# Sigmoid cross-attention, compressed-KV causal self-attention and top-one expert feed-forward layer

A Trainium2 kernel in Tile, and a series of changes to it. Each change is traced through the code, then its result is given.

The loop over 49 context chunks of 512 keys streams ctxT and ctxN by DMA, splits float32 operands into a high and a low F32R half with split, and multiplies the halves with three matmuls in mm3. kp_mm forms the projected keys, scores applies a sigmoid, and av accumulates into the PSUM tiles acc[0] and acc[1], while prepare splits later weights and spills all of them but wv to DRAM. After the loop come the value projection, causal self-attention over rows in halves of 128, and an eight-expert feed-forward in which a one-hot mask keeps one expert per token. Tiles that share a tag share its bufs slots, and a tile takes its slot only once an earlier holder's accesses are over. Tile derives the semaphores from recorded tile accesses, and in_order adds edges that keep each listed engine in program order.

## The inputs

The reference program's inputs, by name, type and shape:

~~~text
x: float32 [1, 256, 512]
ctx_1024: float32 [1, 25088, 512]
L0_xattn_Wq: float32 [128, 512]
L0_xattn_bq: float32 [128]
L0_xattn_Wk: float32 [128, 512]
L0_xattn_bk: float32 [128]
L0_xattn_Wv: float32 [512, 512]
L0_xattn_bv: float32 [512]
L0_attn_W_kv_down: float32 [512, 128]
L0_attn_W_k_up: float32 [128, 512]
L0_attn_W_v_up: float32 [128, 512]
L0_attn_W_q: float32 [512, 512]
L0_attn_W_q_rope: float32 [512, 32]
L0_attn_W_k_rope: float32 [128, 32]
L0_attn_W_o: float32 [512, 512]
L0_ffn_gate_w: float32 [8, 512]
L0_ffn_wg: float32 [8, 512, 128]
L0_ffn_wu: float32 [8, 512, 128]
L0_ffn_wd: float32 [8, 128, 512]
~~~

## The kernel

This version passes the check below.

~~~python
import math
from contextlib import ExitStack
import numpy as np
import concourse.bass as bass
import concourse.tile as tile
from concourse import mybir
from concourse.masks import make_identity
from concourse._compat import with_exitstack
F32 = mybir.dt.float32
F32R = mybir.dt.float32r
BF16 = mybir.dt.bfloat16
AF = mybir.ActivationFunctionType
ALU = mybir.AluOpType
AX = mybir.AxisListType
PSUM = bass.MemoryType.PSUM
DRAM = bass.MemoryType.DRAM
P = 128
T = 256
D = 512
KD = D // P
NKEY = 25088
CK = 512
NCH = NKEY // CK
NT = CK // P
E = 8
NH = 16
LAG = 2
MASKED = -3.0e38
def in_order(tc):
    last = {}
    why = mybir.DependencyInfo(mybir.DependencyClass.NoSync, mybir.DependencyReason.DATA)
    engines = (mybir.EngineType.PE, mybir.EngineType.Activation, mybir.EngineType.DVE, mybir.EngineType.Pool)
    for i in list(tc.nc.cur_bb.bb.instructions):
        if i.engine not in engines:
            continue
        if i.engine in last:
            tc.add_manual_dep(i, last[i.engine], why, reason="in_order")
        last[i.engine] = i.name
@with_exitstack
def body(ctx, tc, a, out, nch=NCH):
    nc = tc.nc
    mm = nc.tensor.matmul
    copy, vcopy, tt2 = nc.scalar.copy, nc.vector.tensor_copy, nc.vector.tensor_tensor
    sb = ctx.enter_context(tc.tile_pool(name="sb", bufs=1))
    psum = ctx.enter_context(tc.tile_pool(name="psum", bufs=1, space=PSUM))
    dram = ctx.enter_context(tc.tile_pool(name="dram", bufs=1, space=DRAM))
    def f(t):
        return t.bitcast(F32)
    def split(hi, lo, src, eng=nc.vector):
        copy(hi, src)
        eng.tensor_tensor(lo, src, f(hi), ALU.subtract)
    def mm3(ps, ahi, alo, bhi, blo, first, last):
        mm(ps, lhsT=ahi, rhs=bhi, start=first, stop=False)
        mm(ps, lhsT=ahi, rhs=blo, start=False, stop=False)
        mm(ps, lhsT=alo, rhs=bhi, start=False, stop=last)
    def pair(name, shape, tag=None, bufs=1):
        return [sb.tile(shape, F32R, tag=f"{tag or name}{i}", name=f"{name}_{i}", bufs=bufs) for i in range(2)]
    def bank(name):
        return psum.tile([P, D], F32, tag="b", name=name, bufs=6)
    def tmp(name):
        return sb.tile([P, D], F32, tag="tmp", name=name, bufs=2)
    def toks(t):
        return slice(t * P, (t + 1) * P)
    ident = sb.tile([P, P], F32, name="ident")
    make_identity(nc, ident)
    half = sb.tile([P, 1], F32, name="half")
    nc.gpsimd.memset(half, -0.5)
    ones = sb.tile([P, 1], F32, name="ones")
    nc.gpsimd.memset(ones, 1.0)
    x_sb = [sb.tile([P, D], F32, tag=f"x{t}", name=f"x_sb{t}") for t in range(2)]
    bq = sb.tile([P, 1], F32, name="bq")
    bk = sb.tile([P, 1], F32, name="bk")
    bv = sb.tile([P, D], F32, name="bv")
    rows = sb.tile([P, 2], F32, name="rows")
    zacc = sb.tile([P, 2, T], F32, name="zacc")
    nc.vector.memset(zacc, 0.0)
    wv = pair("wv", [P, KD * D], "wvo")
    plain = {"wkvd": D, "wqr": 4 * 64, "wkr": 64, "wku": D, "wvu": D, "wq2": KD * D, "gate": KD * E}
    pw = {n: sb.tile([P, w], F32, name=n) for n, w in plain.items()}
    trig = pw["trig"] = sb.tile([64, T], F32, name="trig")
    plain = list(pw)
    spill = {n: dram.tile([P, 2 * w], F32, name=f"sp_{n}") for n, w in (("wo", KD * D), ("gu", E * 2 * D), ("dn", E * D))}
    todo = [("wv", at, None, at) for at in range(0, KD * D, D)]
    todo += [("gu", at, 2 * D, at // (2 * D) * 4 * D + at % (2 * D)) for at in range(0, E * 2 * D, D)]
    todo += [("dn", at, D, 2 * at) for at in range(0, E * D, D)]
    todo += [("wo", at, KD * D, at) for at in range(0, KD * D, D)]
    mask = sb.tile([P, P], F32, name="mask")
    nc.gpsimd.memset(mask, 0.0)
    nc.gpsimd.affine_select(out=mask, in_=mask, compare_op=ALU.is_ge, fill=MASKED, base=0, pattern=[[-1, P]],
                            channel_multiplier=1)
    identr = sb.tile([P, P], F32R, name="identr")
    vcopy(identr, ident)
    iota8 = sb.tile([P, E], F32, name="iota8")
    nc.gpsimd.iota(iota8, pattern=[[1, E]], base=-E, channel_multiplier=0, allow_small_or_imprecise_dtypes=True)
    def layernorm(xn, x, tag):
        n = range(len(x))
        s6 = [sb.tile([P, nc.vector.BN_STATS_DIM], F32, tag="s6", name=f"s6{tag}{i}", bufs=2) for i in n]
        mv = [sb.tile([P, 2], F32, tag="mv", name=f"mv{tag}{i}", bufs=2) for i in n]
        rs = [sb.tile([P, 1], F32, tag="rs", name=f"rs{tag}{i}", bufs=2) for i in n]
        for i in n:
            nc.vector.bn_stats(s6[i], x[i])
            nc.vector.bn_aggr(mv[i], s6[i])
            nc.vector.tensor_scalar(rs[i], mv[i][:, 1:2], 1e-5, None, ALU.add)
            nc.gpsimd.tensor_tensor(rs[i], rs[i], half, ALU.pow)
        for i in n:
            nc.vector.tensor_scalar(xn[i], x[i], mv[i][:, 0:1], rs[i], ALU.subtract, ALU.mult)
    def transposed(ps, src):
        for j in range(KD):
            nc.tensor.transpose(ps[:, toks(j)], src[:, toks(j)], ident)
        return ps.rearrange("p (j t) -> p j t", j=KD)
    rT, rN, sT, sN, kp, zz = {}, {}, {}, {}, {}, {}
    def load_T(c, cut=1):
        rT[c] = sb.tile([P, KD, CK], F32, tag="rT", name=f"rT{c}", bufs=2)
        for j in range(0, KD, KD // cut):
            s = slice(j, j + KD // cut)
            nc.sync.dma_start(rT[c][:, s, :], a["ctxT"][c, :, s, :])
    def load_N(c):
        rN[c] = sb.tile([P, NT, D], F32, tag="rN", name=f"rN{c}", bufs=2)
        nc.sync.dma_start(rN[c], a["ctxN"][c])
    def split_T(c, blocks=(slice(0, KD),), eng=nc.vector):
        if c not in sT:
            sT[c] = [sb.tile([P, KD, CK], F32R, tag=f"T{i}", name=f"T{i}_{c}", bufs=2 - i) for i in range(2)]
        for s in blocks:
            split(sT[c][0][:, s, :], sT[c][1][:, s, :], rT[c][:, s, :], eng)
    def split_N(c, blocks=(slice(0, NT),)):
        if c not in sN:
            sN[c] = pair(f"N{c}", [P, NT, D], "N", 2)
        for s in blocks:
            split(sN[c][0][:, s, :], sN[c][1][:, s, :], rN[c][:, s, :])
    def kp_mm(c, blocks=range(KD)):
        th, tl = sT[c]
        if c not in kp:
            kp[c] = bank(f"kp_ps{c}")
        ps = kp[c]
        for j in blocks:
            mm3(ps, wk[0][:, toks(j)], wk[1][:, toks(j)], th[:, j, :], tl[:, j, :], j == 0, j == KD - 1)
    def kp_out(c):
        ps, kp[c] = kp[c], pair(f"kp{c}", [P, CK], "kp", 2)
        nc.scalar.activation(kp[c][0], ps, AF.Identity, bias=bk)
        nc.vector.scalar_tensor_tensor(kp[c][1], ps, bk, f(kp[c][0]), ALU.add, ALU.subtract)
    def scores(c, p):
        ps = bank(f"sc{c}_{p}").rearrange("p (i t) -> p i t", i=2)
        for i in range(2):
            t = toks(2 * p + i)
            mm3(ps[:, i, :], kp[c][0][:, t], kp[c][1][:, t], qp[0], qp[1], True, True)
        z = sb.tile([P, 2, T], F32, tag="z", name=f"z{c}_{p}", bufs=2)
        nc.scalar.activation(z, ps, AF.Sigmoid, scale=1.0 / math.sqrt(128.0))
        zz[c, p] = pair(f"z{c}_{p}", [P, 2, T], "z", 2 * LAG)
        tt2(zacc, zacc, z, ALU.add)
        split(*zz[c, p], z)
    def av(c, t, q):
        zh, zl = zz[c, t // 2]
        nh, nl = sN[c]
        mm3(acc[q], zh[:, t % 2, toks(q)], zl[:, t % 2, toks(q)], nh[:, t, :], nl[:, t, :],
            c == 0 and t == 0, c == nch - 1 and t == NT - 1)
    def prepare(n):
        for _ in range(min(n, len(todo))):
            name, at, apart, to = todo.pop(0)
            r = sb.tile([P, D], F32, tag="wr", name=f"r_{name}{at}", bufs=2)
            nc.sync.dma_start(r, a[name][:, at:at + D])
            if name == "wv":
                split(wv[0][:, at:at + D], wv[1][:, at:at + D], r)
                continue
            hl = pair(f"w_{name}{at}", [P, D], "w", 2)
            split(*hl, r)
            for i in range(2):
                nc.sync.dma_start(spill[name][:, to + i * apart:to + i * apart + D], f(hl[i]))
    def load_split(n, tag):
        r = sb.tile([P, D], F32, tag="wr", name=f"{n}_r", bufs=2)
        nc.sync.dma_start(r, a[n])
        return r, pair(n, [P, D], tag)
    wk_r, wk = load_split("wk", "wk")
    for t in range(2):
        nc.sync.dma_start(x_sb[t], a["x"][:, t, :])
    wq_r, wq = load_split("wq", "at")
    load_T(0, 4)
    nc.sync.dma_start(bq, a["bq"])
    nc.sync.dma_start(bk, a["bk"])
    load_T(1, 2)
    load_N(0)
    load_T(2)
    load_N(1)
    nc.sync.dma_start(bv, a["bv"])
    acc = [psum.tile([P, D], F32, tag=f"acc{q}", name=f"acc{q}") for q in range(2)]
    xh, xl = pair("xa", [P, KD, T], "oh")
    xn = [tmp(f"xa{tt}") for tt in range(2)]
    warm = sb.tile([P, 1], F32, name="warm")
    nc.scalar.activation(warm, half, AF.Sigmoid)
    split(*wk, wk_r, nc.gpsimd)
    layernorm(xn, x_sb, "a")
    split(*wq, wq_r, nc.gpsimd)
    xps = [transposed(bank(f"xa_ps{tt}"), xn[tt]) for tt in range(2)]
    for j in range(2):
        split_T(0, [j])
        split(xh[:, :, toks(j)], xl[:, :, toks(j)], xps[j])
    split_T(0, [2, 3], nc.gpsimd)
    kp_mm(0, [0, 1])
    qp = pair("qp", [P, T])
    ps = bank("qp_ps")[:, :T]
    for j in range(KD):
        mm3(ps, wq[0][:, toks(j)], wq[1][:, toks(j)], xh[:, j, :], xl[:, j, :], j == 0, j == KD - 1)
    kp_mm(0, [2, 3])
    nc.scalar.activation(qp[0], ps, AF.Identity, bias=bq)
    split_T(1, [0, 1])
    nc.vector.scalar_tensor_tensor(qp[1], ps, bq, f(qp[0]), ALU.add, ALU.subtract)
    kp_out(0)
    split_T(1, [2, 3])
    kp_mm(1, [0, 1])
    scores(0, 0)
    scores(0, 1)
    split_N(0, range(NT))
    kp_mm(1, [2, 3])
    per = -(-len(todo) // max(1, nch - 5))
    late = []
    for c in range(nch):
        nx = c + 1 < nch
        now = (0, 1) if c < nch - LAG else (0,)
        if c >= nch - LAG:
            late += [(c, t) for t in range(NT)]
        if c + 3 < nch:
            load_T(c + 3)
        if c + 2 < nch:
            load_N(c + 2)
        if nx:
            if c:
                kp_mm(c + 1)
                split_N(c + 1)
            kp_out(c + 1)
        if c >= 2:
            prepare(per)
        if c + 2 < nch:
            split_T(c + 2)
        if not c:
            split_N(1)
        for t in range(NT):
            for q in now:
                av(c, t, q)
            if nx and t in (1, 2):
                scores(c + 1, t - 1)
        if c >= 4 and plain:
            n = plain.pop()
            nc.sync.dma_start(pw[n], a[n])
    prepare(len(todo))
    nc.scalar.activation(warm, half, AF.Exp)
    zs = tmp("zs")[:, :T]
    tt2(zs, zacc[:, 0, :], zacc[:, 1, :], ALU.add)
    ps = bank("rows_ps")
    for tt in range(2):
        mm(ps[:, tt:tt + 1], lhsT=zs[:, toks(tt)], rhs=ones, start=True, stop=True)
    vcopy(rows, ps[:, 0:2])
    for tt in range(2):
        nc.vector.scalar_tensor_tensor(x_sb[tt], bv, rows[:, tt:tt + 1], x_sb[tt], ALU.mult, ALU.add)
    x1 = [sb.tile([P, D], F32, name=f"x1{t}") for t in range(2)]
    x2 = [None, None]
    xT = [sb.tile([P, KD, P], F32, tag=f"xT{t}", name=f"xT{t}") for t in range(2)]
    yT = [None, None]
    oh, ol = pair("o", [P, KD, T], "oh")
    xn = [None, None]
    kbd = [sb.tile([P, 2, 4, T], F32, tag="rT", name=f"kbd{i}", bufs=2) for i in range(2)]
    for i in range(2):
        nc.gpsimd.memset(kbd[i], 0.0)
    kr = sb.tile([32, T], F32, name="kr")
    rm = [pair(f"rm{tt}", [P, P * (tt + 1)]) for tt in range(2)]
    sums = sb.tile([P, 2, NH], F32, name="sums")
    gu, dn = [None] * E, [None] * E
    def load_gu(e, tag, bufs):
        gu[e] = sb.tile([P, 2, 2 * D], F32R, tag=tag, name=f"gu{e}", bufs=bufs)
        nc.sync.dma_start(f(gu[e]), spill["gu"][:, e * 4 * D:(e + 1) * 4 * D].rearrange("p (i w) -> p i w", i=2))
    def load_dn(e, tag, bufs):
        dn[e] = pair(f"dn{e}", [P, D], tag, bufs)
        for i in range(2):
            nc.sync.dma_start(f(dn[e][i]), spill["dn"][:, (2 * e + i) * D:(2 * e + i + 1) * D])
    for e, (tag, bufs) in enumerate((("T0", 2), ("T0", 2), ("T1", 1), ("rN", 2), ("rN", 2))):
        load_gu(e, tag, bufs)
    for e, tag in enumerate(("w", "w", "kp", "kp")):
        load_dn(e, tag, 2)
    def O1(tt):
        o = tmp(f"o{tt}")
        copy(o, acc[tt])
        return o
    def O2(tt, o):
        split(oh[:, :, toks(tt)], ol[:, :, toks(tt)], transposed(bank(f"o_ps{tt}"), o))
    def V(tt):
        ps = bank(f"v_ps{tt}")
        for j in range(KD):
            w = slice(j * D, (j + 1) * D)
            mm3(ps, oh[:, j, toks(tt)], ol[:, j, toks(tt)], wv[0][:, w], wv[1][:, w], j == 0, j == KD - 1)
        return ps
    def N1(tt, ps):
        tt2(x1[tt], ps, x_sb[tt], ALU.add)
        xn[tt] = tmp(f"xb{tt}")
        layernorm([xn[tt]], [x1[tt]], f"b{tt}")
    def X(tt):
        copy(xT[tt], transposed(bank(f"xb_ps{tt}"), xn[tt]))
    def prod(ps, tt, w):
        for j in range(KD):
            mm(ps, lhsT=w(j), rhs=xT[tt][:, j, :], start=j == 0, stop=j == KD - 1)
    def rotated(n, dst, ps, tt):
        c = sb.tile([32, P], F32, tag="rc", name=f"rc{n}{tt}")
        s = sb.tile([32, P], F32, tag="rsn", name=f"rsn{n}{tt}")
        tt2(c, ps[0:32], trig[0:32, toks(tt)], ALU.mult)
        tt2(s, ps[32:64], trig[32:64, toks(tt)], ALU.mult)
        tt2(dst, c, s, ALU.add)
    ckv, qr = [None] * 2, [None] * 2
    def CKV(tt):
        ps = bank(f"ckv_ps{tt}")[:, 0:P]
        prod(ps, tt, lambda j: pw["wkvd"][:, toks(j)])
        ckv[tt] = sb.tile([P, P], F32, name=f"ckv{tt}")
        copy(ckv[tt], ps)
    def QR(tt):
        ps = bank(f"qr_ps{tt}")[0:64, 0:P]
        prod(ps, tt, lambda j: pw["wqr"][:, 64 * j:64 * (j + 1)])
        qr[tt] = sb.tile([32, P], F32, name=f"qr{tt}")
        rotated("q", qr[tt], ps, tt)
    def KR(tt):
        ps = bank(f"kr_ps{tt}")[0:64, 0:P]
        mm(ps, lhsT=pw["wkr"], rhs=ckv[tt], start=True, stop=True)
        rotated("k", kr[:, toks(tt)], ps, tt)
    def K(tt):
        for h in range(2):
            ps = bank(f"k_ps{tt}{h}")[:, :2 * P].rearrange("p (g t) -> p g t", g=2)
            for g in range(2):
                mm(ps[:, g, :], lhsT=pw["wku"][:, toks(2 * h + g)], rhs=ckv[tt], start=True, stop=True)
            for j in range(4):
                r = slice(32 * j, 32 * j + 32)
                (vcopy if h else copy)(kbd[h][r, :, j, toks(tt)], ps[r])
    def VS(tt):
        ps = bank(f"vs_ps{tt}")
        mm(ps, lhsT=ckv[tt], rhs=pw["wvu"], start=True, stop=True)
        copy(vs[:, tt, :], ps)
    qps = [None, None]
    def Q(tt, g):
        if g == 0:
            qps[tt] = bank(f"q_ps{tt}").rearrange("p (g t) -> p g t", g=KD)
        prod(qps[tt][:, g, :], tt, lambda j: pw["wq2"][:, j * D + g * P:j * D + (g + 1) * P])
        if g == KD - 1:
            copy(qs[:, tt], qps[tt])
    def RM(tt):
        nk = P * (tt + 1)
        ps = bank(f"rm_ps{tt}")[:, :nk]
        mm(ps, lhsT=qr[tt], rhs=kr[:, :nk], start=True, stop=True)
        r = tmp(f"rm{tt}")[:, :nk]
        tt2(r[:, tt * P:], ps[:, tt * P:], mask, ALU.add)
        if tt:
            vcopy(r[:, :P], ps[:, :P])
        split(*rm[tt], r)
    pv = [None, None]
    pr, pt = {}, {}
    def heads(tt, u):
        return (u, 0, 4) if tt == 0 else (u // 2, 2 * (u % 2), 2)
    def S(tt, u):
        g, h0, n = heads(tt, u)
        nk = P * (tt + 1)
        p3 = bank(f"s{tt}_{u}").rearrange("p (h k) -> p h k", h=n)
        mm(p3, lhsT=qs[:, tt, g, :], rhs=kbd[g // 2][:, g % 2, h0:h0 + n, :nk], start=True, stop=False)
        for i in range(2):
            mm(p3, lhsT=identr, rhs=rm[tt][i][:, None, :].broadcast_to([P, n, nk]), start=False, stop=i == 1)
        mx = sb.tile([P, 4], F32, tag="mx", name=f"mx{tt}_{u}", bufs=4)
        nc.vector.tensor_reduce(mx[:, :n], p3, AX.X, ALU.max)
        nc.vector.tensor_scalar(mx[:, :n], mx[:, :n], -0.125, None, ALU.mult)
        pr[tt, u] = sb.tile([P, D], F32, tag="wr", name=f"pr{tt}_{u}", bufs=2).rearrange("p (h k) -> p h k", h=n)
        for i in range(n):
            h = 4 * g + h0 + i
            nc.scalar.activation(pr[tt, u][:, i, :], p3[:, i, :], AF.Exp, bias=mx[:, i:i + 1], scale=0.125,
                                 accum_out=sums[:, tt, h:h + 1])
    def PT(tt, u):
        n = heads(tt, u)[2]
        ps = bank(f"pt{tt}_{u}")
        for i in range(n):
            for kt in range(tt + 1):
                nc.tensor.transpose(ps[:, toks(i * (tt + 1) + kt)], pr[tt, u][:, i, toks(kt)], ident)
        pt[tt, u] = sb.tile([P, D], F32, tag="z", name=f"pt{tt}_{u}", bufs=2)
        vcopy(pt[tt, u], ps)
    def PV(tt, u):
        g, h0, n = heads(tt, u)
        if u == 0:
            pv[tt] = psum.tile([P, KD, P], F32, tag=f"acc{tt}", name=f"pv{tt}")
        for i in range(n):
            r = slice(32 * (h0 + i), 32 * (h0 + i + 1))
            for kt in range(tt + 1):
                mm(pv[tt][r, g, :], lhsT=vs[:, kt, g * P + r.start:g * P + r.stop],
                   rhs=pt[tt, u][:, toks(i * (tt + 1) + kt)], start=kt == 0, stop=kt == tt)
    rT2, att = [None] * 2, [None] * 2
    def R(tt):
        r = sb.tile([P, NH], F32, tag="r", name=f"r{tt}")
        nc.vector.reciprocal(r, sums[:, tt, :])
        rx = tmp(f"rx{tt}")
        vcopy(rx.rearrange("p (h d) -> p h d", h=NH), r[:, :, None].broadcast_to([P, NH, 32]))
        ps = transposed(bank(f"r_ps{tt}"), rx)
        rT2[tt] = tmp(f"rT{tt}").rearrange("p (g t) -> p g t", g=KD)
        copy(rT2[tt], ps)
    def AT(tt):
        at = tmp(f"at{tt}").rearrange("p (g t) -> p g t", g=KD)
        tt2(at, pv[tt], rT2[tt], ALU.mult)
        att[tt] = [t.rearrange("p (g t) -> p g t", g=KD) for t in pair(f"at{tt}", [P, D], "at")]
        split(*att[tt], at)
    def WO(tt):
        ps = bank(f"wo_ps{tt}")
        for g in range(KD):
            w = slice(g * D, (g + 1) * D)
            mm3(ps, att[tt][0][:, g, :], att[tt][1][:, g, :], wo[0][:, w], wo[1][:, w], g == 0, g == KD - 1)
        x2[tt] = sb.tile([P, D], F32, tag=f"x{tt}", name=f"x2{tt}")
        tt2(x2[tt], ps, x1[tt], ALU.add)
        xn[tt] = tmp(f"xc{tt}")
        layernorm([xn[tt]], [x2[tt]], f"c{tt}")
    def Y(tt):
        ps = transposed(bank(f"xc_ps{tt}"), xn[tt])
        split(yhl[0][:, :, toks(tt)], yhl[1][:, :, toks(tt)], ps)
        yT[tt] = sb.tile([P, KD, P], F32, tag=f"xT{tt}", name=f"yT{tt}")
        copy(yT[tt], ps)
    hot = [None, None]
    def LG(tt):
        ps = bank(f"lg_ps{tt}")[:, 0:E]
        for j in range(KD):
            mm(ps, lhsT=yT[tt][:, j, :], rhs=pw["gate"][:, j * E:(j + 1) * E], start=j == 0, stop=j == KD - 1)
        lg = sb.tile([P, E], F32, tag="lg", name=f"lg{tt}")
        m1 = sb.tile([P, 1], F32, tag="m1", name=f"m1{tt}")
        vcopy(lg, ps)
        nc.vector.tensor_reduce(m1, lg, AX.X, ALU.max)
        nc.vector.scalar_tensor_tensor(lg, lg, m1, iota8, ALU.is_ge, ALU.mult)
        nc.vector.tensor_reduce(m1, lg, AX.X, ALU.min)
        hot[tt] = sb.tile([P, E], F32, name=f"hot{tt}")
        nc.vector.tensor_scalar(hot[tt], iota8, m1, None, ALU.is_equal)
    fo = [None, None]
    gps, inter = {}, {}
    def GU(tt, e, i):
        if i == 0:
            gps[tt, e] = bank(f"gu{tt}_{e}").rearrange("p (e w) -> p e w", e=2)
        w = gu[e + i]
        for j in range(KD):
            s = slice(2 * j * P, 2 * (j + 1) * P)
            mm3(gps[tt, e][:, i, :], yhl[0][:, j, toks(tt)], yhl[1][:, j, toks(tt)], w[:, 0, s], w[:, 1, s],
                j == 0, j == KD - 1)
        if i == 0:
            return
        p4 = gps[tt, e].rearrange("p e (i d) -> p e i d", i=2)
        b = e // 2 % 2
        r, q = ft[:, 0, b], ft[:, 1, b]
        nc.scalar.activation(r, p4[:, :, 0, :], AF.Relu)
        nc.vector.scalar_tensor_tensor(q, p4[:, :, 0, :], 0.0, f(r), ALU.max, ALU.mult)
        for k in range(2):
            nc.vector.scalar_tensor_tensor(q[:, k, :], p4[:, k, 1, :], hot[tt][:, e + k:e + k + 1], f(q[:, k, :]),
                                           ALU.mult, ALU.mult)
    def IT(tt, e):
        b = e // 2 % 2
        ps = bank(f"it{tt}_{e}")[:, :2 * P].rearrange("p (e t) -> p e t", e=2)
        for k in range(2):
            nc.tensor.transpose(ps[:, k, :], f(ft[:, 1, b, k, :]), ident)
        split(ft[:, 2, b], ft[:, 3, b], ps)
    def DN(tt, e, k=None):
        b = e // 2 % 2
        if fo[tt] is None:
            fo[tt] = psum.tile([P, D], F32, tag=f"acc{tt}", name=f"fo{tt}")
        for k in (range(2) if k is None else (k,)):
            mm3(fo[tt], ft[:, 2, b, k, :], ft[:, 3, b, k, :], dn[e + k][0], dn[e + k][1], e + k == 0, e + k == E - 1)
    def OUT(tt):
        y = tmp(f"y{tt}")
        tt2(y, fo[tt], x2[tt], ALU.add)
        nc.sync.dma_start(out[toks(tt), :], y)
    def AV1(n):
        for _ in range(min(n, len(late))):
            av(*late.pop(0), 1)
    o0 = O1(0)
    AV1(1)
    O2(0, o0)
    AV1(2)
    N1(0, V(0))
    AV1(5)
    X(0)
    AV1(len(late))
    o1 = O1(1)
    t = sb.tile([P, 4 * D], F32, tag="N0", name="qvs", bufs=2)
    qs = t[:, :2 * D].rearrange("p (i g t) -> p i g t", i=2, g=KD)
    vs = t[:, 2 * D:].rearrange("p (i d) -> p i d", i=2)
    for e, tag in ((5, "N0"), (6, "N1"), (7, "N1")):
        load_gu(e, tag, 2)
    for e in range(4, E):
        load_dn(e, "z", 2 * LAG)
    CKV(0)
    O2(1, o1)
    QR(0)
    KR(0)
    K(0)
    VS(0)
    v1 = V(1)
    wo = pair("wo", [P, KD * D], "wvo")
    for i in range(2):
        nc.sync.dma_start(f(wo[i]), spill["wo"][:, i * KD * D:(i + 1) * KD * D])
    RM(0)
    N1(1, v1)
    for g in range(KD):
        Q(0, g)
    X(1)
    S(0, 0)
    CKV(1)
    S(0, 1)
    QR(1)
    PT(0, 0)
    S(0, 2)
    KR(1)
    PV(0, 0)
    K(1)
    PT(0, 1)
    S(0, 3)
    PV(0, 1)
    VS(1)
    PT(0, 2)
    Q(1, 0)
    PV(0, 2)
    RM(1)
    Q(1, 1)
    PT(0, 3)
    Q(1, 2)
    PV(0, 3)
    Q(1, 3)
    R(0)
    ft = sb.tile([P, 4 * D], F32R, tag="wq2", name="ft").rearrange("p (n b e d) -> p n b e d", n=4, b=2, e=2)
    yhl = pair("y", [P, KD, T], "oh")
    AT(0)
    S(1, 0)
    S(1, 1)
    for u in range(8):
        if u < 6:
            S(1, u + 2)
        PT(1, u)
        if u == 1:
            WO(0)
        if u == 4:
            Y(0)
        if u == 6:
            LG(0)
        if u == 6:
            GU(0, 0, 0)
        if u == 7:
            R(1)
        if u:
            PV(1, u - 1)
    GU(0, 0, 1)
    PV(1, 7)
    AT(1)
    GU(0, 2, 0)
    IT(0, 0)
    GU(0, 2, 1)
    WO(1)
    DN(0, 0)
    GU(0, 4, 0)
    IT(0, 2)
    GU(0, 4, 1)
    DN(0, 2)
    Y(1)
    GU(0, 6, 0)
    IT(0, 4)
    GU(0, 6, 1)
    LG(1)
    DN(0, 4)
    GU(1, 0, 0)
    IT(0, 6)
    GU(1, 0, 1)
    DN(0, 6)
    OUT(0)
    for e in range(2, E, 2):
        GU(1, e, 0)
        IT(1, e - 2)
        GU(1, e, 1)
        DN(1, e - 2, 0)
        if e < E - 2:
            DN(1, e - 2, 1)
    IT(1, E - 2)
    DN(1, E - 4, 1)
    DN(1, E - 2)
    OUT(1)
    in_order(tc)
def _layout(i):
    g = {k: np.asarray(v) for k, v in i.items()}
    def kblk(w):
        k, n = w.shape
        return np.ascontiguousarray(w.reshape(k // P, P, n).transpose(1, 0, 2)).reshape(P, -1)
    ctx = g["ctx_1024"][0]
    r = {}
    r["x"] = g["x"][0].reshape(2, P, D).transpose(1, 0, 2)
    r["ctxN"] = ctx.reshape(NCH, NT, P, D).transpose(0, 2, 1, 3)
    r["ctxT"] = ctx.reshape(NCH, CK, KD, P).transpose(0, 3, 2, 1)
    r["wq"] = kblk(g["L0_xattn_Wq"].T)
    r["wk"] = kblk(g["L0_xattn_Wk"].T)
    r["bq"] = g["L0_xattn_bq"].reshape(P, 1)
    r["bk"] = g["L0_xattn_bk"].reshape(P, 1)
    r["wv"] = kblk(g["L0_xattn_Wv"].T)
    r["bv"] = np.broadcast_to(g["L0_xattn_bv"][None, :], (P, D))
    r["wkvd"] = kblk(g["L0_attn_W_kv_down"])
    r["wku"] = g["L0_attn_W_k_up"]
    r["wvu"] = g["L0_attn_W_v_up"]
    def rope(w):
        sw = np.concatenate([w[:, 16:], w[:, :16]], 1)
        return np.concatenate([w, sw], 1)
    r["wkr"] = kblk(rope(g["L0_attn_W_k_rope"]))
    r["wqr"] = kblk(rope(g["L0_attn_W_q_rope"]))
    r["wq2"] = kblk(g["L0_attn_W_q"])
    r["wo"] = kblk(g["L0_attn_W_o"])
    r["gate"] = kblk(g["L0_ffn_gate_w"].T)
    w = np.stack([g["L0_ffn_wg"], g["L0_ffn_wu"]], 2).reshape(E, KD, P, 2 * P)
    r["gu"] = w.transpose(2, 0, 1, 3).reshape(P, -1)
    r["dn"] = g["L0_ffn_wd"].transpose(1, 0, 2).reshape(P, -1)
    f = np.float32(1.0) / np.float32(10000.0) ** (np.arange(0, 32, 2, dtype=np.float32) / np.float32(32))
    ang = np.outer(np.arange(T, dtype=np.float32), f)
    c, s = np.cos(ang).T, np.sin(ang).T
    r["trig"] = np.concatenate([c, c, -s, s], 0).astype(np.float32)
    return {k: np.ascontiguousarray(v) for k, v in r.items()}
def kernel(**inputs):
    import concourse.bacc as bacc
    from concourse.bass_utils import run_bass_kernel_spmd
    arrays = _layout(inputs)
    nc = bacc.Bacc("TRN2", target_bir_lowering=False, num_devices=1)
    a = {n: nc.dram_tensor(f"in_{n}", v.shape, F32, kind="ExternalInput").ap() for n, v in arrays.items()}
    out = nc.dram_tensor("out_x", (T, D), F32, kind="ExternalOutput").ap()
    with tile.TileContext(nc) as tc:
        body(tc, a, out)
    res = run_bass_kernel_spmd(nc, [{f"in_{n}": v for n, v in arrays.items()}], core_ids=[0])
    return np.asarray(res.results[0]["out_x"]).reshape(1, T, D)
~~~

## The check

Each version is built for the chip and then run in the instruction-level simulator with its race detector on. The run must end, and the outputs must be finite and agree with the reference within bounds. A version can fail by a data race (a PSUM bank conflict among them), a semaphore race, a deadlock, NaN or inf, wrong values, a read of memory that it has not written, or a refusal by the build. The simulator fills memory that was never written with NaN and refuses most reads of bytes that still belong to an earlier tile. Tile gives a tile its slot at its first write; tiles of one tag take their slots in the order in which the code first writes them, while other ready work may be reordered; a deadlock over slots is found when the kernel is built.

## Change 1, to the kernel above

~~~diff
--- before.py
+++ after.py
@@ -186,14 +186,14 @@
     xn = [tmp(f"xa{tt}") for tt in range(2)]
     warm = sb.tile([P, 1], F32, name="warm")
     nc.scalar.activation(warm, half, AF.Sigmoid)
-    split(*wk, wk_r, nc.gpsimd)
+    split(*wk, wk_r)
     layernorm(xn, x_sb, "a")
-    split(*wq, wq_r, nc.gpsimd)
+    split(*wq, wq_r)
     xps = [transposed(bank(f"xa_ps{tt}"), xn[tt]) for tt in range(2)]
     for j in range(2):
         split_T(0, [j])
         split(xh[:, :, toks(j)], xl[:, :, toks(j)], xps[j])
-    split_T(0, [2, 3], nc.gpsimd)
+    split_T(0, [2, 3])
     kp_mm(0, [0, 1])
     qp = pair("qp", [P, T])
     ps = bank("qp_ps")[:, :T]
~~~

The subtractions that form the low halves of wk, of wq and of blocks 2 and 3 of sT[0] move from GpSimd to VectorE. Two things are to be checked: whether each moved subtraction, in the VectorE order that in_order fixes, waits only on work that can finish before it, and whether kp_mm(0, [2, 3]) reads sT[0][1] only after the subtractions for those blocks have landed.

split issues `copy(hi, src)` on ScalarE and then the subtraction, here on VectorE. The wk and wq subtractions wait for the copies of wk_r and wq_r, which hold the two slots of tag wr. Those copies wait for their own DMAs and stand on ScalarE behind the warm activation, which needs the memset of half. The layernorm between them waits for x_sb and for two GpSimd pows, whose rs inputs VectorE wrote a few instructions before. The copies of blocks 2 and 3 stand on ScalarE behind the two xh copies; those wait for the eight transposes of xn, and the layernorm has already written xn. Every wait of a moved subtraction therefore points at earlier work.

`kp_mm(0, [2, 3])` issues six matmuls, and the second of each mm3 reads tl, which is sT[0][1]. VectorE writes `sT[c][1][:, s, :]` for s = 2 and s = 3 earlier in the code, so the read-after-write becomes a semaphore wait on TensorE. Ahead on TensorE stand the transposes, six matmuls of `kp_mm(0, [0, 1])` and twelve for qp. The two subtractions need only the transposes among these, so they land first and no circle closes.

Verdict: it passes the check.

Result: the version passed the check.

## Change 2, on top of change 1

~~~diff
--- before.py
+++ after.py
@@ -29,9 +29,8 @@
 def in_order(tc):
     last = {}
     why = mybir.DependencyInfo(mybir.DependencyClass.NoSync, mybir.DependencyReason.DATA)
-    engines = (mybir.EngineType.PE, mybir.EngineType.Activation, mybir.EngineType.DVE, mybir.EngineType.Pool)
     for i in list(tc.nc.cur_bb.bb.instructions):
-        if i.engine not in engines:
+        if i.engine not in (mybir.EngineType.PE, mybir.EngineType.Activation, mybir.EngineType.DVE):
             continue
         if i.engine in last:
             tc.add_manual_dep(i, last[i.engine], why, reason="in_order")
~~~

in_order no longer chains GpSimd instructions, so only those of TensorE, ScalarE and VectorE are held to program order. Two things are to be checked: whether every GpSimd pair that shares bytes, such as the memset and affine_select on mask, is ordered without that chain, and whether the kbd memsets take the rT slots only after the last split_T reads, with no layernorm pow held behind them.

`nc.gpsimd.memset(mask, 0.0)` writes mask and the affine_select reads and rewrites it. That pair shares a tile, so its dependency comes from the recorded accesses; the edges of in_order are of class NoSync and add only an order of issue. The memset of half and each pow that reads half form another such pair. Each rs tile goes from VectorE's add to the pow and back to VectorE's last tensor_scalar, which frees its slot. Each pair keeps its own ordering.

Tag rT has two slots and holds rT0 to rT48 before kbd0 and kbd1. The last reads are the copy and subtraction of split_T(48), at c = 46; the other slot is free after split_T(47), at c = 45. The two pows of layernorm "a" feed VectorE instructions that precede both splits in the chain, so a memset that waits for one of these splits cannot be placed ahead of those pows. Neither split needs the pows of "b" and "c". The pow of N1(0) may stand on either side, since nothing ahead of it needs kbd bytes. The later pows read rs tiles that VectorE writes after K(0) and RM(0) in its chain, and that work waits for the memsets, so these pows can only be placed behind them. No pow is stuck behind a memset.

Verdict: it passes the check.

Result: the version passed the check.

## Change 3, to the kernel above

~~~diff
--- before.py
+++ after.py
@@ -217,9 +217,8 @@
         now = (0, 1) if c < nch - LAG else (0,)
         if c >= nch - LAG:
             late += [(c, t) for t in range(NT)]
-        if c + 3 < nch:
-            load_T(c + 3)
         if c + 2 < nch:
+            load_T(c + 2)
             load_N(c + 2)
         if nx:
             if c:
~~~

The loop now loads chunk c + 2 of ctxT in iteration c instead of chunk c + 3, while the load_T(2) before the loop stays. Two things are to be checked: whether the two rT2 tiles that load_T(2) creates both get and release a slot of the two-slot tag rT, and whether each split_T(c + 2) reads the rT tile filled for that chunk.

load_T makes a new tile on every call, so tag rT receives rT0, rT1, a first rT2 before the loop, a second rT2 at c = 0, then rT3 onward. The first rT2 is accessed only by its DMA. It takes a slot once split_T(0) has read rT0, and it is released when that DMA is complete. What split_T(0) needs, namely wk, x, wq and the four pieces of rT0, is loaded ahead of it on the sync queue. The second rT2 needs that release or the one of rT1 after `split_T(1, [2, 3])`, which the code issues before the loop. Both tiles get a slot and give it back.

In iteration c, `load_T(c + 2)` precedes split_T(c + 2), and both stand under `c + 2 < nch`. With nch = 49, c = 0 to 46 covers chunks 2 to 48. The second call has rebound `rT[2]`, so split_T(2) reads the second tile, and every later split reads the tile bound in its own iteration. The copy and subtraction wait for that tile's DMA.

Verdict: it passes the check.

Result: the version passed the check.

## Change 4, on top of change 3

~~~diff
--- before.py
+++ after.py
@@ -29,9 +29,8 @@
 def in_order(tc):
     last = {}
     why = mybir.DependencyInfo(mybir.DependencyClass.NoSync, mybir.DependencyReason.DATA)
-    engines = (mybir.EngineType.PE, mybir.EngineType.Activation, mybir.EngineType.DVE, mybir.EngineType.Pool)
     for i in list(tc.nc.cur_bb.bb.instructions):
-        if i.engine not in engines:
+        if i.engine not in (mybir.EngineType.PE, mybir.EngineType.Activation, mybir.EngineType.DVE):
             continue
         if i.engine in last:
             tc.add_manual_dep(i, last[i.engine], why, reason="in_order")
@@ -77,8 +76,7 @@
     wv = pair("wv", [P, KD * D], "wvo")
     plain = {"wkvd": D, "wqr": 4 * 64, "wkr": 64, "wku": D, "wvu": D, "wq2": KD * D, "gate": KD * E}
     pw = {n: sb.tile([P, w], F32, name=n) for n, w in plain.items()}
-    trig = pw["trig"] = sb.tile([64, T], F32, name="trig")
-    plain = list(pw)
+    trig = sb.tile([64, T], F32, name="trig")
     spill = {n: dram.tile([P, 2 * w], F32, name=f"sp_{n}") for n, w in (("wo", KD * D), ("gu", E * 2 * D), ("dn", E * D))}
     todo = [("wv", at, None, at) for at in range(0, KD * D, D)]
     todo += [("gu", at, 2 * D, at // (2 * D) * 4 * D + at % (2 * D)) for at in range(0, E * 2 * D, D)]
@@ -178,7 +176,6 @@
     nc.sync.dma_start(bk, a["bk"])
     load_T(1, 2)
     load_N(0)
-    load_T(2)
     load_N(1)
     nc.sync.dma_start(bv, a["bv"])
     acc = [psum.tile([P, D], F32, tag=f"acc{q}", name=f"acc{q}") for q in range(2)]
@@ -225,20 +222,21 @@
                 kp_mm(c + 1)
                 split_N(c + 1)
             kp_out(c + 1)
+            if not c:
+                split_N(c + 1)
         if c >= 2:
             prepare(per)
         if c + 2 < nch:
             split_T(c + 2)
-        if not c:
-            split_N(1)
         for t in range(NT):
             for q in now:
                 av(c, t, q)
             if nx and t in (1, 2):
                 scores(c + 1, t - 1)
-        if c >= 4 and plain:
-            n = plain.pop()
-            nc.sync.dma_start(pw[n], a[n])
+        if c == 1:
+            for n in plain:
+                nc.sync.dma_start(pw[n], a[n])
+            nc.sync.dma_start(trig, a["trig"])
     prepare(len(todo))
     nc.scalar.activation(warm, half, AF.Exp)
     zs = tmp("zs")[:, :T]
@@ -448,7 +446,7 @@
         split(ft[:, 2, b], ft[:, 3, b], ps)
     def DN(tt, e, k=None):
         b = e // 2 % 2
-        if fo[tt] is None:
+        if e == 0:
             fo[tt] = psum.tile([P, D], F32, tag=f"acc{tt}", name=f"fo{tt}")
         for k in (range(2) if k is None else (k,)):
             mm3(fo[tt], ft[:, 2, b, k, :], ft[:, 3, b, k, :], dn[e + k][0], dn[e + k][1], e + k == 0, e + k == E - 1)
~~~

GpSimd leaves in_order, the early load_T(2) goes, split_N(1) moves up, the pw and trig loads gather at c == 1, and DN creates fo[tt] when e == 0. Two things are to be checked: whether all matmuls of DN(1, 0, 0) and DN(1, 0, 1) accumulate into the fo[1] that OUT(1) reads, and whether rT2 gets its slot and data before split_T(2).

The loop `for e in range(2, E, 2)` starts at e = 2 and calls `DN(1, e - 2, 0)`, then, since 2 < 6, `DN(1, e - 2, 1)`. Inside DN, e is 0 both times. The first call creates fo[1] and issues mm3 for k = 0, whose first matmul has start True. The second call meets `if e == 0:` again, creates a second tile named fo1 and rebinds fo[1]. For k = 1, `e + k == 0` is False, so the first matmul on the new tile has start False and accumulates. Tag acc1 has one slot, so that matmul reads a bank whose bytes the earlier fo1 wrote and the new tile never did. The simulator refuses this.

A chip would not be harmed: by the Trainium skill's page "PSUM — Partial Sum Buffer", the matmul adds where the earlier one set has_written, and the bank is the same.

rT2 is the third tile of tag rT. It takes a slot after split_T(0) has read rT0, and its load precedes split_T(2) in iteration 0. That place holds; the run ends at DN(1, 0, 1).

Verdict: it reads memory that it has not written, or goes out of bounds.

Result: the version read memory that it had not written, or went out of bounds.

~~~text
RuntimeError: Attempt to read data for psum tensor fo1_5322 (id: 223) accessed memory that's potentially conflicting with
  - fo1_5318 (line 450, id: 222)
~~~

## Change 5, on top of change 2

~~~diff
--- before.py
+++ after.py
@@ -116,22 +116,19 @@
     def load_N(c):
         rN[c] = sb.tile([P, NT, D], F32, tag="rN", name=f"rN{c}", bufs=2)
         nc.sync.dma_start(rN[c], a["ctxN"][c])
-    def split_T(c, blocks=(slice(0, KD),), eng=nc.vector):
-        if c not in sT:
-            sT[c] = [sb.tile([P, KD, CK], F32R, tag=f"T{i}", name=f"T{i}_{c}", bufs=2 - i) for i in range(2)]
-        for s in blocks:
-            split(sT[c][0][:, s, :], sT[c][1][:, s, :], rT[c][:, s, :], eng)
-    def split_N(c, blocks=(slice(0, NT),)):
-        if c not in sN:
-            sN[c] = pair(f"N{c}", [P, NT, D], "N", 2)
-        for s in blocks:
-            split(sN[c][0][:, s, :], sN[c][1][:, s, :], rN[c][:, s, :])
-    def kp_mm(c, blocks=range(KD)):
-        th, tl = sT[c]
-        if c not in kp:
-            kp[c] = bank(f"kp_ps{c}")
-        ps = kp[c]
-        for j in blocks:
+    def split_T(c, cut=1):
+        sT[c] = [sb.tile([P, KD, CK], F32R, tag=f"T{i}", name=f"T{i}_{c}", bufs=2 - i) for i in range(2)]
+        r = rT.pop(c)
+        for j in range(0, KD, KD // cut):
+            s = slice(j, j + KD // cut)
+            split(sT[c][0][:, s, :], sT[c][1][:, s, :], r[:, s, :])
+    def split_N(c):
+        sN[c] = pair(f"N{c}", [P, NT, D], "N", 2)
+        split(*sN[c], rN.pop(c))
+    def kp_mm(c):
+        th, tl = sT.pop(c)
+        kp[c] = ps = bank(f"kp_ps{c}")
+        for j in range(KD):
             mm3(ps, wk[0][:, toks(j)], wk[1][:, toks(j)], th[:, j, :], tl[:, j, :], j == 0, j == KD - 1)
     def kp_out(c):
         ps, kp[c] = kp[c], pair(f"kp{c}", [P, CK], "kp", 2)
@@ -177,7 +174,6 @@
     nc.sync.dma_start(bk, a["bk"])
     load_T(1, 2)
     load_N(0)
-    load_T(2)
     load_N(1)
     nc.sync.dma_start(bv, a["bv"])
     acc = [psum.tile([P, D], F32, tag=f"acc{q}", name=f"acc{q}") for q in range(2)]
@@ -188,27 +184,27 @@
     split(*wk, wk_r)
     layernorm(xn, x_sb, "a")
     split(*wq, wq_r)
+    sT[0] = [sb.tile([P, KD, CK], F32R, tag=f"T{i}", name=f"T{i}_0", bufs=2 - i) for i in range(2)]
+    r0 = rT.pop(0)
     xps = [transposed(bank(f"xa_ps{tt}"), xn[tt]) for tt in range(2)]
-    for j in range(2):
-        split_T(0, [j])
-        split(xh[:, :, toks(j)], xl[:, :, toks(j)], xps[j])
-    split_T(0, [2, 3])
-    kp_mm(0, [0, 1])
+    for j in range(KD):
+        split(sT[0][0][:, j, :], sT[0][1][:, j, :], r0[:, j, :])
+        if j < 2:
+            split(xh[:, :, toks(j)], xl[:, :, toks(j)], xps[j])
+    kp_mm(0)
     qp = pair("qp", [P, T])
     ps = bank("qp_ps")[:, :T]
     for j in range(KD):
         mm3(ps, wq[0][:, toks(j)], wq[1][:, toks(j)], xh[:, j, :], xl[:, j, :], j == 0, j == KD - 1)
-    kp_mm(0, [2, 3])
+    kp_out(0)
     nc.scalar.activation(qp[0], ps, AF.Identity, bias=bq)
-    split_T(1, [0, 1])
     nc.vector.scalar_tensor_tensor(qp[1], ps, bq, f(qp[0]), ALU.add, ALU.subtract)
-    kp_out(0)
-    split_T(1, [2, 3])
-    kp_mm(1, [0, 1])
     scores(0, 0)
     scores(0, 1)
-    split_N(0, range(NT))
-    kp_mm(1, [2, 3])
+    split_T(1, 2)
+    kp_mm(1)
+    split_N(0)
+    kp_out(1)
     per = -(-len(todo) // max(1, nch - 5))
     late = []
     for c in range(nch):
@@ -216,29 +212,29 @@
         now = (0, 1) if c < nch - LAG else (0,)
         if c >= nch - LAG:
             late += [(c, t) for t in range(NT)]
-        if c + 3 < nch:
-            load_T(c + 3)
         if c + 2 < nch:
+            load_T(c + 2)
             load_N(c + 2)
-        if nx:
-            if c:
-                kp_mm(c + 1)
-                split_N(c + 1)
+        if nx and c:
+            kp_mm(c + 1)
+            split_N(c + 1)
             kp_out(c + 1)
         if c >= 2:
             prepare(per)
-        if c + 2 < nch:
+        if c + 2 < nch and c:
             split_T(c + 2)
-        if not c:
-            split_N(1)
         for t in range(NT):
             for q in now:
                 av(c, t, q)
             if nx and t in (1, 2):
                 scores(c + 1, t - 1)
-        if c >= 4 and plain:
-            n = plain.pop()
-            nc.sync.dma_start(pw[n], a[n])
+        if c == 0:
+            split_N(1)
+            split_T(2)
+        if c == 1:
+            for n in plain:
+                nc.sync.dma_start(pw[n], a[n])
+            nc.sync.dma_start(trig, a["trig"])
     prepare(len(todo))
     nc.scalar.activation(warm, half, AF.Exp)
     zs = tmp("zs")[:, :T]
@@ -448,7 +444,7 @@
         split(ft[:, 2, b], ft[:, 3, b], ps)
     def DN(tt, e, k=None):
         b = e // 2 % 2
-        if fo[tt] is None:
+        if e == 0:
             fo[tt] = psum.tile([P, D], F32, tag=f"acc{tt}", name=f"fo{tt}")
         for k in (range(2) if k is None else (k,)):
             mm3(fo[tt], ft[:, 2, b, k, :], ft[:, 3, b, k, :], dn[e + k][0], dn[e + k][1], e + k == 0, e + k == E - 1)
~~~

The opening and loop are reordered around simpler split_T, split_N and kp_mm, load_T runs two chunks ahead, the pw loads gather at c == 1, and DN creates fo[tt] when e == 0. Two things are to be checked: whether each split_T gets the single T1 slot after the previous chunk's kp_mm, and whether DN(1, 0, 0) and DN(1, 0, 1) accumulate into the fo[1] that OUT(1) reads.

Tag T1 has `bufs=2 - i` with i = 1, which is one slot. T1_0 is read by kp_mm(0), whose twelve matmuls precede `split_T(1, 2)` in the code. T1_2 is first written at the end of iteration 0, after kp_mm(1). From c = 1 to c = 46 each iteration issues kp_mm(c + 1) and then split_T(c + 2). Each subtraction thus waits for matmuls already issued, and those need only work that stands earlier in the code. The slot passes on without a circle.

At e = 2 the closing loop calls `DN(1, e - 2, 0)` and then `DN(1, e - 2, 1)`, both with DN's e equal to 0. The test `if e == 0:` creates fo[1] twice. The first tile gets k = 0 with start True. The second, in the single acc1 slot, gets k = 1 with start False, because `e + k == 0` is False. Its first matmul accumulates on bytes that belong to the earlier fo1, which the simulator refuses. A chip would add correctly in that same bank, since the Trainium skill's page "PSUM — Partial Sum Buffer" says a set has_written bit means accumulate.

Verdict: it reads memory that it has not written, or goes out of bounds.

Result: the version read memory that it had not written, or went out of bounds.

~~~text
RuntimeError: Attempt to read data for psum tensor fo1_5313 (id: 223) accessed memory that's potentially conflicting with
  - fo1_5309 (line 448, id: 222)
~~~

## Change 6, to the kernel above

~~~diff
--- before.py
+++ after.py
@@ -435,24 +435,24 @@
             return
         p4 = gps[tt, e].rearrange("p e (i d) -> p e i d", i=2)
         b = e // 2 % 2
-        r, q = ft[:, 0, b], ft[:, 1, b]
+        r, q = fr[:, b], fq[:, b]
         nc.scalar.activation(r, p4[:, :, 0, :], AF.Relu)
-        nc.vector.scalar_tensor_tensor(q, p4[:, :, 0, :], 0.0, f(r), ALU.max, ALU.mult)
+        nc.vector.scalar_tensor_tensor(q, p4[:, :, 0, :], 0.0, r, ALU.max, ALU.mult)
         for k in range(2):
-            nc.vector.scalar_tensor_tensor(q[:, k, :], p4[:, k, 1, :], hot[tt][:, e + k:e + k + 1], f(q[:, k, :]),
+            nc.vector.scalar_tensor_tensor(q[:, k, :], p4[:, k, 1, :], hot[tt][:, e + k:e + k + 1], q[:, k, :],
                                            ALU.mult, ALU.mult)
     def IT(tt, e):
         b = e // 2 % 2
         ps = bank(f"it{tt}_{e}")[:, :2 * P].rearrange("p (e t) -> p e t", e=2)
         for k in range(2):
-            nc.tensor.transpose(ps[:, k, :], f(ft[:, 1, b, k, :]), ident)
-        split(ft[:, 2, b], ft[:, 3, b], ps)
+            nc.tensor.transpose(ps[:, k, :], fq[:, b, k, :], ident)
+        split(ft[:, 0, b], ft[:, 1, b], ps)
     def DN(tt, e, k=None):
         b = e // 2 % 2
         if fo[tt] is None:
             fo[tt] = psum.tile([P, D], F32, tag=f"acc{tt}", name=f"fo{tt}")
         for k in (range(2) if k is None else (k,)):
-            mm3(fo[tt], ft[:, 2, b, k, :], ft[:, 3, b, k, :], dn[e + k][0], dn[e + k][1], e + k == 0, e + k == E - 1)
+            mm3(fo[tt], ft[:, 0, b, k, :], ft[:, 1, b, k, :], dn[e + k][0], dn[e + k][1], e + k == 0, e + k == E - 1)
     def OUT(tt):
         y = tmp(f"y{tt}")
         tt2(y, fo[tt], x2[tt], ALU.add)
@@ -514,7 +514,8 @@
     PV(0, 3)
     Q(1, 3)
     R(0)
-    ft = sb.tile([P, 4 * D], F32R, tag="wq2", name="ft").rearrange("p (n b e d) -> p n b e d", n=4, b=2, e=2)
+    ft = sb.tile([P, 2 * D], F32R, tag="wq2", name="ft").rearrange("p (n b e d) -> p n b e d", n=2, b=2, e=2)
+    fr, fq = (sb.tile([P, 2, 2, P], F32, tag=f"wk{i}", name=f"f{i}") for i in range(2))
     yhl = pair("y", [P, KD, T], "oh")
     AT(0)
     S(1, 0)
~~~

GU now writes its intermediates to new tiles fr and fq under the wk tags, IT transposes fq and splits into a halved ft, and DN reads the two halves there. Two things are to be checked: whether fr and fq take the wk0 and wk1 slots only after the last kp_mm read, and whether IT rewrites half b of ft only after the DN that reads its earlier contents.

wk0 and wk1 have one slot each, written by the opening split and read by kp_mm. The last such call is kp_mm(48), at c = 47. fr and fq are first written in GU(0, 0, 1), by the Relu and the scalar_tensor_tensor after it; GU(0, 0, 0) returns before them. Each needs 512 float32 per partition, the size of a wk half. Their first writes wait for the release after kp_mm(48), which TensorE issues long before GU. The slots are free in time.

IT writes half `b = e // 2 % 2` of ft, and DN reads the same half. IT(0, 4) reuses half 0 after DN(0, 0), IT(0, 6) half 1 after DN(0, 2), IT(1, 0) half 0 after DN(0, 4), and IT(1, 2) half 1 after DN(0, 6). IT(1, 4) follows DN(1, 0, 1), and IT(1, 6) follows DN(1, 2, 1). The overlap is recorded, so the copy and subtraction wait for those matmuls. fq is safe likewise: GU(0, 4, 1) rewrites half 0 after IT(0, 0), and GU(0, 6, 1) half 1 after IT(0, 2).

Verdict: it passes the check.

Result: the version passed the check.

## Change 7, to the kernel above

~~~diff
--- before.py
+++ after.py
@@ -237,9 +237,10 @@
                 av(c, t, q)
             if nx and t in (1, 2):
                 scores(c + 1, t - 1)
-        if c >= 4 and plain:
-            n = plain.pop()
-            nc.sync.dma_start(pw[n], a[n])
+        if c == 1:
+            for n in plain:
+                nc.sync.dma_start(pw[n], a[n])
+            nc.sync.dma_start(trig, a["trig"])
     prepare(len(todo))
     nc.scalar.activation(warm, half, AF.Exp)
     zs = tmp("zs")[:, :T]
@@ -449,7 +450,7 @@
         split(ft[:, 2, b], ft[:, 3, b], ps)
     def DN(tt, e, k=None):
         b = e // 2 % 2
-        if fo[tt] is None:
+        if e == 0:
             fo[tt] = psum.tile([P, D], F32, tag=f"acc{tt}", name=f"fo{tt}")
         for k in (range(2) if k is None else (k,)):
             mm3(fo[tt], ft[:, 2, b, k, :], ft[:, 3, b, k, :], dn[e + k][0], dn[e + k][1], e + k == 0, e + k == E - 1)
~~~

All plain loads move to iteration c == 1 with an added load of trig, and DN creates fo[tt] when e == 0 instead of when it is None. Two things are to be checked: whether each pw tile, trig included, is loaded in full and its writes ordered before its first read, and whether DN(1, 0, 0) and DN(1, 0, 1) accumulate into the fo[1] that OUT(1) reads.

`plain = list(pw)` holds eight names, the seven weights and "trig". At c == 1 each `pw[n]` receives one DMA over the whole tile, and trig a second one from the same `a["trig"]`. Those two write the same bytes, so the second waits for the first. The readers CKV, QR, KR, K, VS, Q and LG are called after the loop and wait for the DMAs of their tiles. Each tile is whole at its first read.

In the closing loop at e = 2, `DN(1, e - 2, 0)` creates fo[1] in the one slot of tag acc1 and issues three matmuls for k = 0, the first with start True. `DN(1, e - 2, 1)` follows with DN's e again 0, so `if e == 0:` makes a second fo1 tile. With k = 1, `e + k == 0` is False and start is False. The first matmul on this unwritten tile therefore accumulates on bytes the earlier fo1 owns, and the simulator refuses it. On a chip both tiles are one bank with has_written set, so the sum would be right, as the Trainium skill's page "PSUM — Partial Sum Buffer" describes.

Verdict: it reads memory that it has not written, or goes out of bounds.

Result: the version read memory that it had not written, or went out of bounds.

~~~text
RuntimeError: Attempt to read data for psum tensor fo1_5323 (id: 223) accessed memory that's potentially conflicting with
  - fo1_5319 (line 454, id: 222)
~~~

## Change 8, on top of change 1

~~~diff
--- before.py
+++ after.py
@@ -193,17 +193,16 @@
     for j in range(2):
         split_T(0, [j])
         split(xh[:, :, toks(j)], xl[:, :, toks(j)], xps[j])
-    split_T(0, [2, 3])
-    kp_mm(0, [0, 1])
+    split_T(0, [2, 3], nc.gpsimd)
+    kp_mm(0)
     qp = pair("qp", [P, T])
     ps = bank("qp_ps")[:, :T]
     for j in range(KD):
         mm3(ps, wq[0][:, toks(j)], wq[1][:, toks(j)], xh[:, j, :], xl[:, j, :], j == 0, j == KD - 1)
-    kp_mm(0, [2, 3])
+    split_T(1, [0, 1])
+    kp_out(0)
     nc.scalar.activation(qp[0], ps, AF.Identity, bias=bq)
-    split_T(1, [0, 1])
     nc.vector.scalar_tensor_tensor(qp[1], ps, bq, f(qp[0]), ALU.add, ALU.subtract)
-    kp_out(0)
     split_T(1, [2, 3])
     kp_mm(1, [0, 1])
     scores(0, 0)
~~~

Blocks 2 and 3 of sT[0] get their low half on GpSimd, kp_mm(0) runs whole before the qp matmuls, and split_T(1, [0, 1]) and kp_out(0) move ahead of the qp activation. Two things are to be checked: whether kp_mm(0) reads sT[0][1] only after the GpSimd subtractions, and whether T1_1 can take the single T1 slot without kp_mm(0) waiting on work behind it.

`split_T(0, [2, 3], nc.gpsimd)` puts two subtractions on GpSimd, behind the two pows of layernorm "a". Each reads `rT[0]` and the high half that ScalarE copied, both in SBUF, and writes block 2 or 3 of sT[0][1]. kp_mm(0) issues twelve matmuls; for j = 2 and j = 3 the second matmul of mm3 reads those blocks as tl. The read-after-write becomes a semaphore wait on TensorE. The ScalarE work in front needs only the loads of wk, wq and rT0, the memset of half and the transposes, which TensorE issues before kp_mm(0). The reads follow the subtractions.

Tag T1 has one slot. T1_1 is first written by VectorE in `split_T(1, [0, 1])` and waits until kp_mm(0) has read T1_0. Behind it on VectorE stand the scalar_tensor_tensor of kp_out(0) and the one for qp[1]. kp_mm(0) needs neither: its inputs are wk and sT[0], whose VectorE subtractions come earlier in the chain, plus the two on GpSimd. The qp matmuls read wq, xh and xl, also finished earlier. kp_mm(0) completes, the slot is released, and VectorE goes on.

Verdict: it passes the check.

Result: the version passed the check.
